# Two-layer graph network with segment softmax, attention heads and layer normalisation

A Trainium2 kernel in raw Bass, and a series of changes to it. Each change is traced through the code, then its result is given.

Layer 0 sorts its work into 52 blocks of 32 steps of 128 edge slots. In each `period`, Pool gathers source rows, the vector engine forms head logits and softmax exponents with scans over `resets`, the tensor engine sums the weighted rows in three bf16 parts, and `scan_steps` carries running sums through `state`, whose columns are copied into `acc`. The sums are then divided, projected and added to the rows of `x` held in `x1`, normalised by the scalar engine and written to a table. Layer 1 gathers pairs of rows for each of 98 tiles, transposes and projects them, applies a four-head softmax in `attend_group`, adds the result to `x1` and normalises again. Every queue runs by itself, and explicit semaphores order all buffers, PSUM banks and transfers.

## The inputs

The reference program's inputs, by name, type and shape:

~~~text
x: float32 [12500, 256]
src: int32 [200000]
dst: int32 [200000]
L0_gnn_U: float32 [4, 256, 16]
L0_gnn_Dmat: float32 [256, 256]
L0_gnn_head_w: float32 [4]
L1_gnn_weight: float32 [256, 256]
L1_gnn_attn_l: float32 [4, 64]
L1_gnn_attn_r: float32 [4, 64]
~~~

## The kernel

This version passes the check below. Parts that the changes do not touch are left out, as marked.

~~~python
from contextlib import ExitStack
import numpy as np
import concourse.bass as bass
from concourse import mybir
from concourse.alu_op_type import AluOpType as ALU
F32 = mybir.dt.float32
I32 = mybir.dt.int32
BF16 = mybir.dt.bfloat16
ACT = mybir.ActivationFunctionType
AX_X = mybir.AxisListType.X
P = 128
N = 12500
E = 200000
D = 256
DC = D // P
K, R = 4, 16
KR = K * R
H, O = 4, 64
HO = H * O
NT = -(-N // P)
ET = -(-E // P)
LASTN = N - (NT - 1) * P
B = 32
S = -(-(ET + NT) // P) * P
SG = S // P
NB = S // B
G = 8
NG = B // G
Q = 4
NSPARE = 4
ZP = 3
AW = KR + K
XW = HO + H
WW = XW + H
NEG = -1e30
PAD = P * (NT + 2)
ETA, LAM, EPS = 0.5, 0.1, 1e-5
T7 = 7
NG7 = NT // T7
HALVES = ((0, 4), (4, T7))
YT = 2
NY = NT // YT
ADDED_BY_PE = (0, 2, 4, 6)
YB = 4
XB = 6
L1_GROUPS = tuple((n, min(n + 7, NT - 7)) for n in range(0, NT - 7, 7)) + ((NT - 7, NT - 3), (NT - 3, NT))
NL1 = len(L1_GROUPS)
SCAN_PARTS = tuple((c, min(c + 6, AW)) for c in range(0, AW, 6))
assert NT % YT == 0 and NY == NB - 3 and G == 2 * Q
assert NG7 // 2 == 7 and NT % (2 * T7) == 0 and S % (2 * B) == 0 and ET + NT <= S and E % P in (0, 64)
def spread(ap, axis, n):
    shape = list(ap.shape)
    shape[axis] = n
    return ap.broadcast_to(shape)
class Count:
    def __init__(self):
        self.base, self.n, self.i, self.per = 0, 0, None, 0
    def loop(self, i, per):
        self.base, self.n, self.i, self.per = self.base + self.n, 0, i, per
    def end(self, trips):
        assert self.n == self.per, (self.n, self.per)
        self.base, self.n, self.i, self.per = self.base + self.per * trips, 0, None, 0
    def next(self):
        self.n += 1
        return self.base + self.n + (self.i * self.per if self.i is not None else 0)
def program(nc, x, src, dst, u, dmat, head_w, weight, attn_l, attn_r, out):
    ctx = ExitStack()
    with ctx:
        def sb(name, shape, dt=F32):
            return ctx.enter_context(nc.sbuf_tensor(name, shape, dt))
        def sem(name):
            return ctx.enter_context(nc.semaphore(name))
        dst_rows = nc.dram_tensor("dst_rows", (S, P), I32).ap()
        src_rows = nc.dram_tensor("src_rows", (S, P), I32).ap()
        reset_rows = nc.dram_tensor("reset_rows", (S, P), F32).ap()
        z_table = nc.dram_tensor("z_table", (NT * P, KR), F32).ap()
        xmz_table = nc.dram_tensor("xmz_table", (NT * P, D), F32).ap()
        x1_table = nc.dram_tensor("x1_table", (NT * P, D), F32).ap()
        arena = sb("arena", [P, NT * D])
        at = [0]
        def part(width):
            a = arena[:, at[0]:at[0] + width]
            at[0] += width
            assert at[0] <= NT * D
            return a
# ... lines 86 to 98 left out
        keeprow = ulast[0:1, :]
        spare = oflat[0:1, 2 * S:3 * S]
        arowf = oflat[0:1, 3 * S:4 * S]
        junk = oflat[:, 2 * S:3 * S]
        dloc = oflat[:, 3 * S:4 * S].rearrange("p (g e) -> p g e", e=P)
        cont = diag.rearrange("p (g e) -> p g e", e=P)
        okrow = ulast.rearrange("p (g e) -> p g e", e=P)
        srcf = junk.rearrange("p (g e) -> p g e", e=P)
        acc = sb("acc", [P, NT + 1 + NSPARE, AW])
        zf = acc[:, :, :].rearrange("p t c -> p (t c)")[:, 0:NT * KR].rearrange("p (t c) -> p t c", c=KR)
        xto = sb("xto", [P, 2, T7, WW])
        xto_flat = xto[:, :, :, :].rearrange("p h t c -> p (h t c)")
        dst_sb = xto_flat[:, 0:S].bitcast(I32).rearrange("p (g e) -> p g e", e=P)
        src_sb = xto_flat[:, S:2 * S].bitcast(I32).rearrange("p (g e) -> p g e", e=P)
        zs_flat = zs.rearrange("p h j c -> p (h j c)")
        dst_step = zs_flat[:, 0:S].bitcast(I32).rearrange("p (g e) -> p g e", e=P)
        src_step = zs_flat[:, S:2 * S].bitcast(I32).rearrange("p (g e) -> p g e", e=P)
        wparts = xto_flat[:, 0:B * ZP * AW // 2].bitcast(BF16).rearrange("p (j s c) -> p j s c", s=ZP, c=AW)
        sslot = sb("sslot", [P, S], I32)
# ... lines 118 to 159 left out
        def xpart(width):
            a = xin_flat[:, xat[0]:xat[0] + width]
            xat[0] += width
            assert xat[0] <= 2 * T7 * D
            return a
        prod = xpart(G * KR).rearrange("p (j c) -> p j c", j=G)
        fwd0, fwd, rev0, rev, xexp, eexp = [xpart(P) for _ in range(6)]
        xTb_flat = xTb[:, :, :, :].rearrange("p h t d -> p (h t d)")
        state = xTb_flat[:, 0:AW * (B + 1)].rearrange("p (c j) -> p c j", c=AW)
        yat = AW * (B + 1)
        resets = xTb_flat[:, yat:yat + 2 * (P + 1)].rearrange("p (h e) -> p h e", h=2)
        yat += 2 * (P + 1)
        logits = xTb_flat[:, yat:yat + 2 * P].rearrange("p (h q) -> p h q", h=2)
        dspace = sb("dspace", [P, 2, YT, D])
        dm, gs = dspace[:, 0], dspace[:, 1]
        gT = dspace[:, :, :, :].rearrange("p h t d -> p h (t d)")
        ur = sb("ur", [P, DC, K, R])
        wur = sb("wur", [P, DC, K, R])
        wx = sb("wx", [P, DC, WW])
        attn = sb("attn", [1, 2 * HO])
        hw = sb("hw", [1, 3, K])
        hsum = sb("hsum", [1, 3])
        mz = sb("mz", [P, DC, D])
        w3 = sb("w3", [KR, D])
        wtmp = gs
# ... lines 185 to 193 left out
        lg = sb("lg", [P, 2, T7, H])
        lmax = sb("lmax", [P, T7, 2])
        tmp = agn[:, 0, :, :]
        xmz_buf = [xto[:, 0, :, 0:D], xto[:, 1, :, 0:D], xin[:, 0], xin[:, 1], xTb[:, 0], xTb[:, 1]]
        psum = [ctx.enter_context(nc.psum_tensor(f"bank{i}", [P, 512], F32)) for i in range(8)]
        sum_ps = psum[0:2]
        tr_ps = [p[:, :].bitcast(BF16) for p in psum[2:4]]
        zd_ps = psum[4:6]
        mid_ps, row_ps = psum[6], psum[7]
        edges_in, u_in, weights_in = sem("edges_in"), sem("u_in"), sem("weights_in")
        rows_out, resets_out = sem("rows_out"), sem("resets_out")
        x_in = [sem(f"x_in{i}") for i in range(2)]
        z_rest = sem("z_rest")
        weights_read = sem("weights_read")
        stats_ready = sem("stats_ready")
        z_out = sem("z_out")
        iotas, consts = sem("iotas"), sem("consts")
        v_step = sem("v_step")
        pads_set, diag_ready, bcast_ready, walk_ready = sem("pads_set"), sem("diag_ready"), sem("bcast_ready"), sem("walk_ready")
# ... lines 213 to 249 left out
        FULL = E // P
        HALF = E - FULL * P
        G12 = (SG - 1) * P
        def rows_of(table, t, n):
            return table[bass.ds(t * P, n * P), :].rearrange("(t p) c -> p t c", p=P)
        def summed_by_dve(n):
            return sum(t % T7 not in ADDED_BY_PE for t in range(n + 1))
        block = ctx.enter_context(nc.Block())
        @block.sync
        def _(sp):
# ... lines 260 to 266 left out
            def load_x(buf, g, signal):
                if type(g) is int and g == NG7 - 1:
                    sp.dma_start(xin[:, buf, 0:T7 - 1, :], rows_of(x, g * T7, T7 - 1)).then_inc(signal[buf], 16)
                    sp.dma_start(xin[0:LASTN, buf, T7 - 1, :], x[N - LASTN:N, :]).then_inc(signal[buf], 16)
                else:
                    sp.dma_start(xin[:, buf, :, :], rows_of(x, g * T7, T7)).then_inc(signal[buf], 16)
# ... lines 273 to 278 left out
            sp.dma_start(wx[:, :, 0:HO], weight.rearrange("(c p) d -> p c d", p=P)).then_inc(weights_in, 16)
            sp.dma_start(attn[0:1, 0:HO], attn_r.rearrange("(a h) o -> a (h o)", a=1)).then_inc(weights_in, 16)
            sp.dma_start(attn[0:1, HO:2 * HO], attn_l.rearrange("(a h) o -> a (h o)", a=1)).then_inc(weights_in, 16)
            sp.dma_start(hw[0:1, 0, :], head_w.rearrange("(a h) -> a h", a=1)).then_inc(weights_in, 16)
            def next_x(g, h):
                sp.wait_ge(xt_ps, T7 * (g + 1))
                load_x(h, g + 2, x_in)
            def z_to_table(g):
                sp.wait_ge(zf_copied, 2 * (g + 1))
                sp.dma_start(rows_of(z_table, g * T7, T7), zf[:, bass.ds(g * T7, T7), :]).then_inc(z_out, 16)
# ... lines 289 to 303 left out
            def load_resets(b, h):
                sp.dma_start(resets[:, h, 0:P], spread(reset_rows[bass.ds(b * B, B), :].rearrange("j (a e) -> j a e", a=1), 1, K)
                             ).then_inc(resets_in[h], 16)
# ... lines 307 to 309 left out
            def load_tiles(n):
                if type(n) is int and n == NY - 1:
                    sp.dma_start(dspace[0:LASTN, 0, YT - 1, :], x[N - LASTN:N, :]).then_inc(x_last_in, 16)
                    sp.wait_ge(x_last_in, 16)
                    sp.dma_start(dspace[:, 0, 0:YT - 1, :], rows_of(x, n * YT, YT - 1)).then_inc(xe_in, 16)
                else:
                    sp.dma_start(dspace[:, 0, :, :], rows_of(x, n * YT, YT)).then_inc(xe_in, 16)
            def turn(b, h, store, load):
                sp.wait_ge(x_ready, b - 1)
# ... lines 319 to 331 left out
            def load_rows(g):
                if g == NG7 - 1:
                    sp.dma_start(x1[:, g * T7:NT - 1, :], rows_of(x, g * T7, T7 - 1)).then_inc(x2_in[g], 16)
                    sp.dma_start(x1[0:LASTN, NT - 1, :], x[N - LASTN:N, :]).then_inc(x2_in[g], 16)
                else:
                    sp.dma_start(x1[:, g * T7:(g + 1) * T7, :], rows_of(x, g * T7, T7)).then_inc(x2_in[g], 16)
            def load_xmz(g):
                sp.dma_start(xmz_buf[g % XB], rows_of(xmz_table, g * T7, T7)).then_inc(xmz_in[g % XB], 16)
            sp.wait_ge(zd_ready, NG * NB)
            for g in range(5):
                load_rows(g)
            sp.wait_ge(xmz_out, 16 * NY)
            sp.wait_ge(sums_ps, (B // Q) * NB)
            for g in range(2):
                load_xmz(g)
            sp.wait_ge(parts_ready, NG * NB)
            for g in range(5, 8):
                load_rows(g)
            sp.wait_ge(scan_done, NB)
            for g in range(2, 4):
                load_xmz(g)
            for g in range(8, NG7):
                load_rows(g)
            sp.wait_ge(state_stored, S)
            for g in range(4, XB):
                load_xmz(g)
# ... lines 358 to 363 left out
            for g, (n0, n1) in enumerate(L1_GROUPS):
                sp.wait_ge(out_ready, g + 1)
                if n1 == NT:
                    sp.dma_start(out[N - LASTN:N, :], x1[0:LASTN, NT - 1, :]).then_inc(out_sent[0], 16)
                    n1 = NT - 1
                sp.dma_start(rows_of(out, n0, n1 - n0), x1[:, n0:n1, :]).then_inc(out_sent[g % 2], 16)
            sp.wait_ge(out_sent[0], 16 * ((NL1 + 1) // 2 + 1))
            sp.wait_ge(out_sent[1], 16 * (NL1 // 2))
            sp.wait_ge(z_out, 16 * NG7)
        @block.gpsimd
        def _(pool):
            nc.gpsimd.iota(iota_i[:, :], [[1, P]], base=0, channel_multiplier=0).then_inc(iotas, 1)
            nc.gpsimd.iota(stepno_i[:, :], [[P, SG]], base=0, channel_multiplier=1).then_inc(iotas, 1)
            pool.wait_ge(iotas, 2)
            nc.gpsimd.iota(arow, [[0, S // NSPARE], [1, NSPARE]], base=NT + 1, channel_multiplier=0).then_inc(iotas, 1)
            pool.wait_ge(walk_ready, 1)
            pool.wait_ge(rows_out, 32)
            for table, tile in ((dst_rows, dst_step), (src_rows, src_step)):
                for g in range(SG):
                    pool.indirect_dma_start(tile[:, g, :], None, table,
                                            bass.IndirectOffsetOnAxis(ap=istep_i[:, g:g + 1], axis=0)).then_inc(tiles_gathered, 16)
            pool.wait_ge(z_out, 16 * NG7)
            def gather_block(h, free):
                for g in range(NG):
                    if free is not None:
                        pool.wait_ge(parts_ready, free + g + 1)
                        nc.gpsimd.nop(nofuse=True)
                    for j in range(g * G, (g + 1) * G):
                        pool.indirect_dma_start(zs[:, h, j, 0:KR], None, z_table,
                                                bass.IndirectOffsetOnAxis(ap=sidx[:, h, j:j + 1], axis=0)).then_inc(gathered[h][g], 16)
            for b in range(2):
                pool.wait_ge(idx_ready, b + 1)
                gather_block(b, None)
            with nc.gpsimd.Fori(1, NB // 2) as i:
                for h in range(2):
                    pool.wait_ge(idx_ready, 2 * i + h + 1)
                    nc.gpsimd.nop(nofuse=True)
                    gather_block(h, (2 * i + h - 2) * NG)
            b = NB - 2
            pool.wait_ge(scan_done, b + 1)
            pool.wait_ge(state_stored, B * b)
            for g in range(NG):
                _, tiles = nc.values_load_multi_w_load_instructions(
                    arow[0:1, b * B + g * G:b * B + (g + 1) * G], engines=[mybir.EngineType.Pool], min_val=0, max_val=NT + NSPARE,
                    skip_runtime_bounds_check_because="the vector engine has clamped the node tile")
                for u in range(g * G, (g + 1) * G):
                    if u >= NSPARE:
                        pool.wait_ge(state_stored, B * b + u - NSPARE + 1)
                    nc.gpsimd.tensor_copy(acc[:, bass.ds(tiles[u % G], 1), :].rearrange("p a c -> p (a c)"), state[:, :, 1 + u]
                                          ).then_inc(state_stored, 1)
            for g in range(NG7):
                pool.wait_ge(rec_ready, 1 if g < 2 else 2)
                a = acc[:, g * T7:(g + 1) * T7, 0:KR].rearrange("p t (k r) -> p t k r", r=R)
                nc.gpsimd.tensor_tensor(a, a, spread(rec[:, g * T7:(g + 1) * T7, :].rearrange("p t (k a) -> p t k a", a=1), 3, R),
                                        ALU.mult).then_inc(agn_ready, 1)
            pool.wait_ge(table_out, 16 * NG7)
            for n in range(NT):
                h, t = n // T7 % 2, n % T7
                if n >= 2 * T7:
                    pool.wait_ge(gT_ps, n - 2 * T7 + 1)
                pool.indirect_dma_start(xin[:, h, t, :], None, x1_table,
                                        bass.IndirectOffsetOnAxis(ap=src1[:, n:n + 1], axis=0)).then_inc(rows_in[h][t], 16)
                pool.indirect_dma_start(xTb[:, h, t, :], None, x1_table,
                                        bass.IndirectOffsetOnAxis(ap=dst1[:, n:n + 1], axis=0)).then_inc(rows_in[h][t], 16)
        @block.vector
        def _(dve):
            vn = Count()
            PERIOD_STEPS = 3 + 9 + 3
            V = nc.vector
            V.memset(dst_sb[:, SG - 1, :], PAD)
            V.memset(src_sb[:, SG - 1, :], 0).then_inc(pads_set, 1)
            V.memset(ones[:, :], 1.0).then_inc(v_step, 1)
            vn.next()
            V.memset(arena[:, at[0]:NT * D], 0.0)
            V.memset(rnext[0:1, P - K:P], 0.0)
            V.memset(backx[0:1, P - K:P], NEG)
            V.memset(z3[:, NT, :, :], 0.0)
            V.memset(carry[0:1, P:P + K], NEG).then_inc(v_step, 1)
            vn.next()
            dve.wait_ge(iotas, 2)
            V.tensor_copy(iota_b[:, :], iota_i[:, :])
            V.tensor_copy(iota_row[:, :], iota_i[:, :]).then_inc(v_step, 1)
            dve.wait_ge(v_step, vn.next())
# ... lines 447 to 459 left out
            dve.wait_ge(v_step, vn.next())
            V.tensor_tensor(lastt[:, :], lastt_i[:, :], stepno[:, :], ALU.add).then_inc(v_step, 1)
            dve.wait_ge(v_step, vn.next())
            for g in range(SG):
# ... lines 464 to 477 left out
            dve.wait_ge(v_step, vn.next())
            V.tensor_scalar(tstep[:, :], tstep[:, :], float(NT), None, ALU.min).then_inc(v_step, 1)
            dve.wait_ge(v_step, vn.next())
            V.tensor_scalar(tneg[:, :], tstep[:, :], -float(P), None, ALU.mult).then_inc(v_step, 1)
            dve.wait_ge(v_step, vn.next())
            dve.wait_ge(weights_in, 16 * 5)
# ... lines 484 to 486 left out
            dve.wait_ge(prep_exp, 1)
            V.tensor_reduce(hsum[0:1, 1:2], hw[0:1, 2, :], AX_X, ALU.add).then_inc(v_step, 1)
            dve.wait_ge(v_step, vn.next())
            V.reciprocal(hsum[0:1, 2:3], hsum[0:1, 1:2]).then_inc(v_step, 1)
            dve.wait_ge(v_step, vn.next())
            V.tensor_scalar(hw[0:1, 1, :], hw[0:1, 2, :], hsum[0:1, 2:3], None, ALU.mult).then_inc(prep_read, 1)
            dve.wait_ge(prep_ps, 1)
            V.tensor_copy(gs[:, :, :].rearrange("p c d -> p (c d)"), psum[4][:, :]).then_inc(prep_read, 1)
            V.tensor_tensor(wur[:, :, :, :].rearrange("p c k r -> p k c r"), ur[:, :, :, :].rearrange("p c k r -> p k c r"),
                            spread(spread(psum[5][:, 0:K].rearrange("p (k a b) -> p k a b", a=1, b=1), 2, DC), 3, R), ALU.mult).then_inc(prep_read, 1)
            dve.wait_ge(tiles_gathered, 32 * SG)
            for g in range(SG):
# ... lines 499 to 586 left out
            for s in range(2):
                for half in range(2):
                    ts = slice(half * NT // 2, (half + 1) * NT // 2)
                    dve.wait_ge(z_parts, 2 * s + half + 1)
                    to = zf[:, ts, :] if s == 0 else z3[:, ts, ZP - 1, :]
                    V.tensor_tensor(to, zf[:, ts, :], z3[:, ts, s, :], ALU.subtract).then_inc(z_rest, 1)
            def copy_indices(b, h):
                V.tensor_copy(didx[:, h, :], dslot[:, bass.ds(b * B, B)]).then_inc(v_step, 1)
                dve.wait_ge(v_step, vn.next())
            def make_onehot(b, h, g, reused):
                if reused and g == 0:
                    dve.wait_ge(sums_ps, (b - 1) * (B // Q))
                for j in range(g * G, (g + 1) * G):
                    last = V.tensor_scalar(onehot[:, h, j, :], iota_b[:, :], didx[:, h, j:j + 1], None, ALU.is_equal)
                last.then_inc(onehot_ready, 1)
            def head_products(b, h, g, uses):
                dve.wait_ge(zd_ready, NG * b + g + 1)
                dve.wait_ge(gathered[h][g], 16 * G * uses)
                V.tensor_tensor(prod[:, :, :], zs[:, h, g * G:(g + 1) * G, 0:KR],
                                zd_ps[g % 2][:, :].rearrange("p (j c) -> p j c", j=G), ALU.mult).then_inc(zd_used, 1)
                dve.wait_ge(zd_used, NG * b + g + 1)
                last = V.tensor_reduce(logits[:, h, g * G * K:(g + 1) * G * K], prod[:, :, :].rearrange("p j (k r) -> p (j k) r", r=R),
                                       AX_X, ALU.add)
                if g == NG - 1:
                    last.then_inc(logits_ready, 1)
                else:
                    last.then_inc(v_step, 1)
                    dve.wait_ge(v_step, vn.next())
            def copy_next_indices(b, h):
                V.tensor_copy(sidx[:, h, :], sslot[:, bass.ds(b * B, B)]).then_inc(idx_ready, 1)
            def by_head(row, k):
                return row.rearrange("a (j k) -> a j k", k=K)[:, :, k]
            def scan_steps(b, first, last=False):
                dve.wait_ge(keep_ready, b + 1)
                for c0, c1, r in ((0, KR, R), (KR, AW, 1)):
                    k1 = keepf[:, c0:c1, 1].rearrange("p (k r) -> p k r", r=r)
                    f = fac[:, :].rearrange("p (k a) -> p k a", a=1)
                    scaled = V.scalar_tensor_tensor(k1, spread(f, 2, r) if r > 1 else f, 1.0, k1, ALU.add, ALU.mult)
                scaled.then_inc(v_step, 1)
                dve.wait_ge(v_step, vn.next())
                dve.wait_ge(sums_copied, (b + 1) * (B // Q))
                if not first:
                    dve.wait_ge(state_stored, B * b)
                for c0, c1 in SCAN_PARTS:
                    part_done = V.tensor_tensor_scan(state[:, c0:c1, :].rearrange("p c j -> p (c j)"), keepf[:, c0:c1, :].rearrange("p c j -> p (c j)"),
                                                     sums[:, c0:c1, :].rearrange("p c j -> p (c j)"), 0.0, ALU.mult, ALU.add)
                part_done.then_inc(scan_done, 1)
                if not last:
                    dve.wait_ge(scan_done, b + 1)
                    V.tensor_copy(sums[:, :, 0], state[:, :, B]).then_inc(v_step, 1)
                    dve.wait_ge(v_step, vn.next())
            def period(b, h, uses, reused=True, more_idx=True, more=True):
                first = type(b) is int and b == 0
                rs = resets[:, h, :]
                rs_rev = rs[:, P:0:-1]
                def next_onehot(g):
                    if more:
                        make_onehot(b + 1, 1 - h, g, reused)
                for g in range(NG):
                    head_products(b, h, g, uses)
                if more_idx:
                    copy_next_indices(b + 2, h)
                dve.wait_ge(resets_in[h], 16 * uses)
                V.tensor_reduce(inmin[:, :], rs[:, 1:P], AX_X, ALU.min)
                dve.wait_ge(lt_ready, b + 1)
                V.tensor_tensor_scan(fwd0, rs[:, 0:P], mid_ps[:, 0:P], NEG, ALU.add, ALU.max).then_inc(ends_ready, 1)
                if more:
                    copy_indices(b + 1, 1 - h)
                next_onehot(0)
# ... lines 656 to 659 left out
                V.tensor_tensor(rmin[0:1, :], rows[0:1, 1, :], rows[0:1, 2, :], ALU.min)
                V.tensor_tensor(rnext[0:1, 0:P - K], rows[0:1, 1, 0:P - K], rows[0:1, 2, K:P], ALU.add).then_inc(v_step, 1)
                dve.wait_ge(v_step, vn.next())
                for k in range(K):
# ... lines 664 to 669 left out
                dve.wait_ge(v_step, vn.next())
                V.tensor_tensor_scan(fwd, rs[:, 0:P], mid_ps[:, 0:P], ccol[:, :], ALU.add, ALU.max).then_inc(v_step, 1)
                dve.wait_ge(v_step, vn.next())
                V.tensor_tensor_scan(rev0[:, ::-1], rs_rev, fwd[:, ::-1], NEG, ALU.add, ALU.max).then_inc(heads_ready, 1)
                next_onehot(2)
                dve.wait_ge(heads_row, b + 1)
# ... lines 676 to 679 left out
                dve.wait_ge(v_step, vn.next())
                V.tensor_tensor(backx[0:1, 0:P - K], back[0:1, K:P], rows[0:1, 2, K:P], ALU.add).then_inc(back_ready, 1)
                V.tensor_tensor(ratio[0:1, 0, :], carry[0:1, 0:K], rows[0:1, 2, 0:K], ALU.add).then_inc(v_step, 1)
                next_onehot(3)
                dve.wait_ge(v_step, vn.next())
                V.tensor_tensor(ratio[0:1, 0, :], ratio[0:1, 0, :], back[0:1, 0:K], ALU.subtract)
                dve.wait_ge(back_col, b + 1)
                V.tensor_copy(dcol[:, :], row_ps[:, 385:386]).then_inc(v_step, 1)
                dve.wait_ge(v_step, vn.next())
                V.tensor_tensor_scan(rev[:, ::-1], rs_rev, fwd[:, ::-1], dcol[:, :], ALU.add, ALU.max).then_inc(v_step, 1)
                dve.wait_ge(v_step, vn.next())
                V.tensor_tensor(xexp, mid_ps[:, 0:P], rev, ALU.subtract).then_inc(x_ready, 1)
                if not first:
                    scan_steps(b - 1, type(b) is int and b == 1)
                dve.wait_ge(et_ready, b + 1)
                V.tensor_copy(zs[:, h, :, KR:AW], mid_ps[:, 0:P].rearrange("p (j k) -> p j k", k=K)).then_inc(weights_read, 1)
                dve.wait_ge(weights_read, b + 1)
                for g in range(NG):
                    z = zs[:, h, g * G:(g + 1) * G, 0:KR].rearrange("p j (k r) -> p j k r", r=R)
                    w = spread(zs[:, h, g * G:(g + 1) * G, KR:AW].rearrange("p j (k a) -> p j k a", a=1), 3, R)
                    V.tensor_tensor(z, z, w, ALU.mult).then_inc(weighted, 1)
                dve.wait_ge(scale_ready, b + 1)
                V.tensor_scalar(fac[:, :], row_ps[:, 386:386 + K], 1.0, first_col[:, h:h + 1], ALU.subtract, ALU.mult).then_inc(v_step, 1)
                dve.wait_ge(v_step, vn.next())
                for s, rounded, left in ((0, hi_ready, rest_ready), (1, mid_ready, parts_ready)):
                    for g in range(NG):
                        js = slice(g * G, (g + 1) * G)
                        dve.wait_ge(rounded, NG * b + g + 1)
                        V.tensor_tensor(zs[:, h, js, :] if s == 0 else wparts[:, js, ZP - 1, :], zs[:, h, js, :], wparts[:, js, s, :],
                                        ALU.subtract).then_inc(left, 1)
# ... lines 710 to 724 left out
            for t0, t1 in ((0, 2 * T7), (2 * T7, NT)):
                V.tensor_scalar(rec[:, t0:t1, :], acc[:, t0:t1, KR:AW], 1e-16, None, ALU.add).then_inc(v_step, 1)
                dve.wait_ge(v_step, vn.next())
                V.reciprocal(rec[:, t0:t1, :], rec[:, t0:t1, :]).then_inc(rec_ready, 1)
            def inverse_variance(h, m, ready):
                V.tensor_scalar(rstd[:, h, 0:m, 2], mv[:, h, 0:m, 1], EPS, None, ALU.add).then_inc(v_step, 1)
                dve.wait_ge(v_step, vn.next())
                V.reciprocal(rstd[:, h, 0:m, 2], rstd[:, h, 0:m, 2]).then_inc(ready, 1)
            def norm_bias(h, m, g, rooted, ready):
                dve.wait_ge(rooted, g + 1)
                V.scalar_tensor_tensor(rstd[:, h, 0:m, 1], mv[:, h, 0:m, 0], -1.0, rstd[:, h, 0:m, 0], ALU.mult, ALU.mult).then_inc(ready, 1)
            def row(n):
                return x1[:, n, :]
            def add_rows(n):
                g, t = n // T7, n % T7
                summed = psum[2 + n % YB][:, 0:D] if t in ADDED_BY_PE else xmz_buf[g % XB][:, t, :]
                return V.scalar_tensor_tensor(row(n), summed, 0.0, row(n), ALU.max, ALU.add)
            added = 0
            for k in range(NT + 6):
                if k < NT:
# ... lines 745 to 749 left out
                    if t not in ADDED_BY_PE:
                        b = xmz_buf[g % XB][:, t, :]
                        V.tensor_tensor(b, psum[2 + k % YB][:, 0:D], b, ALU.add).then_inc(y_summed, 1)
                if 1 <= k <= NT:
                    n = k - 1
# ... lines 755 to 779 left out
            def attend_group(g, n0, n1):
                h, m = g % 2, n1 - n0
                z = lg[:, h, 0:m, :]
                rowsg = xto[:, h, 0:m, 0:HO].rearrange("p t (h o) -> p t h o", h=H)
                dve.wait_ge(xt1_copied, n1)
                V.scalar_tensor_tensor(z, xto[:, h, 0:m, HO:XW], 0.01, xto[:, h, 0:m, HO:XW], ALU.mult, ALU.max).then_inc(v_step, 1)
                dve.wait_ge(v_step, vn.next())
                V.tensor_reduce(lmax[:, 0:m, 0:1], z, AX_X, ALU.max).then_inc(v_step, 1)
                dve.wait_ge(v_step, vn.next())
                V.tensor_tensor(z, z, spread(lmax[:, 0:m, 0:1], 2, H), ALU.subtract).then_inc(lg_ready, 1)
                dve.wait_ge(lg_exp, g + 1)
                V.tensor_reduce(lmax[:, 0:m, 0:1], z, AX_X, ALU.add).then_inc(v_step, 1)
                dve.wait_ge(v_step, vn.next())
                V.reciprocal(lmax[:, 0:m, 1:2], lmax[:, 0:m, 0:1]).then_inc(v_step, 1)
                dve.wait_ge(v_step, vn.next())
                V.tensor_tensor(z, z, spread(lmax[:, 0:m, 1:2], 2, H), ALU.mult).then_inc(v_step, 1)
                dve.wait_ge(v_step, vn.next())
                for t0 in range(0, m, 2):
                    ts = slice(t0, min(t0 + 2, m))
                    last = V.tensor_tensor(rowsg[:, ts], rowsg[:, ts], spread(z[:, ts, :].rearrange("p t (h a) -> p t h a", a=1), 3, O), ALU.mult)
                last.then_inc(v_step, 1)
                dve.wait_ge(v_step, vn.next())
                V.tensor_reduce(tmp[:, 0:m, :], rowsg.rearrange("p t h o -> p t o h"), AX_X, ALU.add).then_inc(xt_used, 1)
                dve.wait_ge(xt_used, g + 1)
                y = x1[:, n0:n1, :].rearrange("p t (h o) -> p t h o", h=H)
                for t0 in range(0, m, 2):
                    ts = slice(t0, min(t0 + 2, m))
                    last = V.tensor_tensor(y[:, ts], y[:, ts], spread(tmp[:, ts, :].rearrange("p t (a o) -> p t a o", a=1), 2, H), ALU.add)
                last.then_inc(v_step, 1)
                dve.wait_ge(v_step, vn.next())
                V.nop(nofuse=True)
                for t in range(m):
                    last = V.bn_stats(stats[:, t, :], row(n0 + t))
                last.then_inc(v_step, 1)
                dve.wait_ge(v_step, vn.next())
                V.nop(nofuse=True)
                for t in range(m):
                    last = V.bn_aggr(mv[:, h, t, :], stats[:, t, :])
# ... lines 818 to 827 left out
        def _(pe):
            T = nc.tensor
            def steps_of(b, g):
                _, tiles = nc.values_load_multi_w_load_instructions(
                    trow[0:1, bass.ds(b * B + g * G, G)], engines=[mybir.EngineType.PE], min_val=0, max_val=NT,
                    skip_runtime_bounds_check_because="the vector engine has clamped the node tile")
                return tiles
# ... lines 835 to 839 left out
            def transpose_x(h, t, r):
                for c in range(DC):
                    last = T.transpose(psum[r][:, c * P:(c + 1) * P], xin[:, h, t, c * P:(c + 1) * P], ident[:, :])
                last.then_inc(xt_ps, 1)
# ... lines 844 to 852 left out
            def turn_half(g, q):
# ... lines 854 to 858 left out
                last.then_inc(zf_ps, 1)
            def project(i, first, last_one, between=None):
                for h in range(2):
                    if h == 1 and between is not None:
                        between()
                    g = 2 * i + h
                    pe.wait_ge(x_in[h], 16 * (i + 1) + (16 if last_one and h == 1 else 0))
                    for t in range(T7):
                        if t >= 2 or not (first and h == 0):
# ... lines 868 to 897 left out
            def transpose_table(n, table):
                pe.wait_ge(tab_read, n + 1)
                for g in range(SG):
                    last = T.transpose(psum[4 + g // 4][:, (g % 4) * P:(g % 4 + 1) * P], table[:, g, :], ident[:, :])
                last.then_inc(tab_ps, 1)
# ... lines 903 to 913 left out
            def tiles_by_step():
                pe.wait_ge(tab_read, 3)
                for g in range(SG):
                    last = T.matmul(psum[4 + g // 4][0:1, (g % 4) * P:(g % 4 + 1) * P], tstep[:, g:g + 1], ident[:, :], start=True, stop=True)
                last.then_inc(tab_ps, 1)
# ... lines 919 to 959 left out
            def period(b, h, more=True, dense=True):
                def next_transposes(g):
                    if more:
                        transpose_onehots(b + 1, 1 - h, g)
# ... lines 964 to 995 left out
                pe.wait_ge(e_ready, b + 1)
                T.transpose(mid_ps[:, 0:P], eexp, ident[:, :]).then_inc(et_ready, 1)
                pe.wait_ge(ratio_ready, b + 1)
                T.matmul(row_ps[:, 386:386 + K], ones[0:1, :], ratio[0:1, 1, :], start=True, stop=True).then_inc(scale_ready, 1)
# ... lines 1000 to 1048 left out
                    if t == ADDED_BY_PE[0]:
                        pe.wait_ge(xmz_in[g % XB], 16 * (g // XB + 1))
                    last = T.matmul(psum[2 + n % YB][:, 0:D], ident[:, :], xmz_buf[g % XB][:, t, :], start=False, stop=True)
                last.then_inc(y_ps, 1)
                if t == 0 and 1 <= g < NG7 - 1:
                    transpose_sums(g + 1)
            def transpose_rows(n):
                h, t = n // T7 % 2, n % T7
                pe.wait_ge(rows_in[h][t], 32 * (n // (2 * T7) + 1))
                if n >= 2:
                    pe.wait_ge(gT_ready, n - 1)
                for a, rows_of_tile in enumerate((xin, xTb)):
                    for c in range(DC):
                        last = T.transpose(psum[n % 2][:, (a * DC + c) * P:(a * DC + c + 1) * P], rows_of_tile[:, h, t, c * P:(c + 1) * P], ident[:, :])
                last.then_inc(gT_ps, 1)
            def project_rows(n):
                if n >= YB:
                    pe.wait_ge(xt1_copied, n - YB + 1)
                pe.wait_ge(gT_ready, n + 1)
                to = psum[2 + n % YB]
                for c in range(DC):
                    T.matmul(to[:, 0:XW], gT[:, n % 2, (DC + c) * P:(DC + c + 1) * P], wx[:, c, 0:XW], start=(c == 0), stop=False)
                for c in range(DC):
                    last = T.matmul(to[:, HO:XW], gT[:, n % 2, c * P:(c + 1) * P], wx[:, c, XW:WW], start=False, stop=(c == DC - 1))
                last.then_inc(xt1_ps, 1)
            for n in range(NT + 1):
                if n < NT:
                    transpose_rows(n)
                if n >= 1:
                    project_rows(n - 1)
        @block.scalar
        def _(act):
            A = nc.scalar
            def copy_zT(g, q):
                t0, t1 = HALVES[q]
                act.wait_ge(zT_ps, 2 * g + q + 1)
                if not (type(g) is int and g == 0):
                    act.wait_ge(zf_ps, 2 * g + q - 1)
                A.activation(zT[:, t0 * P:t1 * P], psum[2 + q][0:KR, 0:(t1 - t0) * P], ACT.Copy).then_inc(zT_copied, 1)
            def copy_z(g, q):
                t0, t1 = HALVES[q]
                act.wait_ge(zf_ps, 2 * g + q + 1)
                A.activation(zf[:, bass.ds(g * T7 + t0, t1 - t0), :].rearrange("p t c -> p (t c)"), psum[2 + q][:, 0:(t1 - t0) * KR],
                             ACT.Copy).then_inc(zf_copied, 1)
            def project(i, first):
                for h in range(2):
                    g = 2 * i + h
                    for t in range(T7):
                        act.wait_ge(xt_ps, T7 * g + t + 1)
                        A.activation(xTb[:, h, t, :], psum[(h + t) % 2][:, 0:D], ACT.Copy).then_inc(xt_copied, 1)
                        if not (first and h == 0):
                            if t == 1:
# ... lines 1101 to 1117 left out
            for s in range(2):
                for half in range(2):
# ... lines 1120 to 1122 left out
                    else:
                        act.wait_ge(zf_copied, 2 * NG7)
                    A.activation(z3[:, ts, s, :], zf[:, ts, :], ACT.Copy).then_inc(z_parts, 1)
            def store_states(b, g):
                _, tiles = nc.values_load_multi_w_load_instructions(
# ... lines 1128 to 1145 left out
            def copy_keeps(b):
                A.activation(keepf[:, :, 1:B + 1], spread(keep[:, bass.ds(b * B, B)].rearrange("p (a j) -> p a j", a=1), 1, AW),
                             ACT.Copy).then_inc(keep_ready, 1)
# ... lines 1149 to 1160 left out
            def period(b, h, more=True, dense=True):
# ... lines 1162 to 1181 left out
                if dense:
                    act.wait_ge(xmz_ps, b)
                    if not (type(b) is int and b == 1):
                        act.wait_ge(xmz_out, 16 * (b - 1))
                    A.activation(xmz, zd_ps[1][:, :], ACT.Copy, bias=-ETA * LAM).then_inc(xmz_copied, 1)
                if not first:
                    act.wait_ge(sums_ps, (B // Q) * b)
                for s, made, rounded in ((0, weighted, hi_ready), (1, rest_ready, mid_ready)):
                    for g in range(NG):
                        js = slice(g * G, (g + 1) * G)
                        act.wait_ge(made, NG * b + g + 1)
                        A.activation(wparts[:, js, s, :], zs[:, h, js, :], ACT.Copy).then_inc(rounded, 1)
                copy_sums(b, first, not more)
                if not first and more:
# ... lines 1196 to 1209 left out
            def root(g, h, m, variance, ready):
                act.wait_ge(variance, g + 1)
                A.activation(rstd[:, h, 0:m, 0], rstd[:, h, 0:m, 2], ACT.Sqrt).then_inc(ready, 1)
            def copy_sums_T(g):
                if g >= 2:
                    act.wait_ge(y_ps, (g - 1) * T7)
                for q in range(2):
                    act.wait_ge(aT_ps, 2 * g + q + 1)
                    n = 4 if q == 0 else T7 - 4
                    A.activation(aT[g % 2][:, q * 4 * P:(q * 4 + n) * P], psum[q][0:KR, 0:n * P], ACT.Copy).then_inc(aT_ready, 1)
            def norm_row(n, h, t):
                return A.activation(x1[:, n, :], x1[:, n, :], ACT.Identity, bias=rstd[:, h, t, 1:2], scale=rstd[:, h, t, 0:1])
            copy_sums_T(0)
            copy_sums_T(1)
            for g in range(NG7):
                if g + 2 < NG7:
                    copy_sums_T(g + 2)
                root(g, g % 2, T7, var_ready, rstd_ready)
                act.wait_ge(nb_ready, g + 1)
                for t in range(T7):
                    norm_row(g * T7 + t, g % 2, t).then_inc(x1_ready, 1)
            def copy_rows_T(n):
                act.wait_ge(gT_ps, n + 1)
                if n >= 2:
                    act.wait_ge(xt1_ps, n - 1)
                A.activation(gT[:, n % 2, :], psum[n % 2][:, :], ACT.Copy).then_inc(gT_ready, 1)
            def copy_xt(n, g, n0):
                act.wait_ge(xt1_ps, n + 1)
                if n == n0 and g >= 2:
                    act.wait_ge(xt_used, g - 1)
                A.activation(xto[:, g % 2, n - n0, 0:XW], psum[2 + n % YB][:, 0:XW], ACT.Copy).then_inc(xt1_copied, 1)
            def exp_logits(g, n0, n1):
                act.wait_ge(lg_ready, g + 1)
                z = lg[:, g % 2, 0:n1 - n0, :]
                A.activation(z, z, ACT.Exp).then_inc(lg_exp, 1)
            def finish_group(g, n0, n1):
                root(g, g % 2, n1 - n0, var2_ready, rstd2_ready)
                act.wait_ge(nb2_ready, g + 1)
                for n in range(n0, n1):
                    last = norm_row(n, g % 2, n - n0)
                last.then_inc(out_ready, 1)
            copy_rows_T(0)
            for g, (n0, n1) in enumerate(L1_GROUPS):
                for n in range(n0, n1):
                    if n + 1 < NT:
                        copy_rows_T(n + 1)
                    copy_xt(n, g, n0)
                    if g >= 1 and n == n0:
                        exp_logits(g - 1, *L1_GROUPS[g - 1])
                    if g >= 1 and n == min(n0 + 5, n1 - 1):
                        finish_group(g - 1, *L1_GROUPS[g - 1])
            exp_logits(NL1 - 1, *L1_GROUPS[-1])
            finish_group(NL1 - 1, *L1_GROUPS[-1])
_INS = ["x", "src", "dst", "L0_gnn_U", "L0_gnn_Dmat", "L0_gnn_head_w", "L1_gnn_weight", "L1_gnn_attn_l", "L1_gnn_attn_r"]
def kernel(**inputs):
    import concourse.bacc as bacc
    from concourse.bass_utils import run_bass_kernel_spmd
    nc = bacc.Bacc("TRN2", target_bir_lowering=False, num_devices=1)
    arrays, args = {}, []
    for name in _INS:
        a = np.ascontiguousarray(inputs[name])
        arrays[f"in_{name}"] = a
        args.append(nc.dram_tensor(f"in_{name}", a.shape, mybir.dt.from_np(a.dtype), kind="ExternalInput").ap())
    out = nc.dram_tensor("out_0", (N, D), F32, kind="ExternalOutput").ap()
# ... lines 1274 to 1277 left out
~~~

## The check

Each version is built for the chip and then run in the instruction-level simulator with its race detector on. The run must end, and the outputs must be finite and agree with the reference within bounds. A version can fail by a data race (a PSUM bank conflict among them), a semaphore race, a deadlock, NaN or inf, wrong values, a read of memory that it has not written, or a refusal by the build. The simulator fills memory that was never written with NaN and refuses most reads of bytes that still belong to an earlier tile.

## Change 1, to the kernel above

~~~diff
--- before.py
+++ after.py
@@ -643,6 +643,8 @@
                     if more:
                         make_onehot(b + 1, 1 - h, g, reused)
                 for g in range(NG):
+                    if not more and g == NG - 1:
+                        scan_steps(b - 1, False)
                     head_products(b, h, g, uses)
                 if more_idx:
                     copy_next_indices(b + 2, h)
~~~

The change makes the last `period` call `scan_steps(b - 1, False)` before its final `head_products`, leaving the later call under `if not first` as printed. Two things are to be checked: whether `keepf[:, :, 1]`, `sums[:, :, 0]` and `scan_done` are each updated exactly once per block, and whether the `keep_ready`, `sums_copied` and `state_stored` waits at the earlier position can be met there.

In the last `period`, b = 51, the new line runs `scan_steps(b - 1, False)` for block 50 after three of the four `head_products`. The call after `xexp` stands under `if not first:`, which does not test `more`, so block 50 is scanned again. Each call multiplies `keepf[:, :, 1]` by `fac` plus 1, rewrites `state`, raises `scan_done` and reseeds `sums[:, :, 0]`. All three updates happen twice.

Both calls ask for `keep_ready` 51, `sums_copied` 408 and `state_stored` 1600. What lets the first call pass still holds at the second, so none of these waits delays it.

The first call lifts `scan_done` from 50 to 51, and `pool.wait_ge(scan_done, b + 1)` with b = 50 lets Pool copy `state[:, :, 1 + u]` into `acc` for 32 values of u. Pool starts at `state_stored` 1600, so its increments lie above that count. The second scan writes `state`, a view of `xTb`, at 1600, and no line puts it after Pool's reads. The doubled factor only spoils values that this racing write produces.

Verdict: it fails with a data race.

Result: the version failed with a data race.

~~~text
RaceCondition: Single-core race (core 0)
WRITE(xTb) without proper synchronization with prior op READ(xTb) which is Pool instruction #1730, but this WRITE is only synchronized with Pool instructions through #8.
Prior Instruction I-1204 :  PL TensorCopy out=[dt.float32@acc_set:R[Pool_tmp_1209][[7004, 128], [1, 68]]] in=[dt.float32@xTb_set+32:[[3584, 128], [33, 68]]]  update:S[state_stored]++1
Current Instruction I-3075 : DVE TensorScalarPtr wait:S[state_stored]>=1600 out=[dt.float32@xTb_set:[[3584, 128], [1, 198]]] in=[dt.float32@xin_set:[[3584, 128], [1, 198]], 0, dt.float32@arena_set+22752:[[25088, 128], [1, 198]]] op0=AluOpType.mult reverse0=False op1=AluOpType.add reverse1=False apply_transpose=False is_tensor_scalar_addr=False is_scalar_tensor_tensor=True is_tensor_tensor_scan=True negate_second_output=False 
~~~

## Change 2, to the kernel above

~~~diff
--- before.py
+++ after.py
@@ -802,10 +802,7 @@
                 V.tensor_reduce(tmp[:, 0:m, :], rowsg.rearrange("p t h o -> p t o h"), AX_X, ALU.add).then_inc(xt_used, 1)
                 dve.wait_ge(xt_used, g + 1)
                 y = x1[:, n0:n1, :].rearrange("p t (h o) -> p t h o", h=H)
-                for t0 in range(0, m, 2):
-                    ts = slice(t0, min(t0 + 2, m))
-                    last = V.tensor_tensor(y[:, ts], y[:, ts], spread(tmp[:, ts, :].rearrange("p t (a o) -> p t a o", a=1), 2, H), ALU.add)
-                last.then_inc(v_step, 1)
+                V.tensor_tensor(y, y, spread(tmp[:, 0:m, :].rearrange("p t (a o) -> p t a o", a=1), 2, H), ALU.add).then_inc(v_step, 1)
                 dve.wait_ge(v_step, vn.next())
                 V.nop(nofuse=True)
                 for t in range(m):
~~~

The change replaces the loop that adds `tmp` to `y` two tiles at a time with one `tensor_tensor` over all `m` tiles. Two things are to be checked: whether the access patterns of `y` and the spread `tmp` fit one instruction and pair the same elements, and whether `v_step` still rises by the one step that `vn.next()` expects before `bn_stats` reads `x1`.

`y` is `x1[:, n0:n1, :]` split into h = 4 and o = 64, so its free sizes are m, 4 and 64. The spread `tmp[:, 0:m, :]` has the same sizes, with step 0 along h. The loop's slices had the same three free dimensions, with 2 or 1 in place of m, and the Trainium skill (DVE: scalar operands, raw-bit mode, write accounting and state across instructions) lists the layout `s3s3d3_tt` as three 3-D patterns. With m equal to 7, 4 or 3, element (t, h, o) of `y` meets (t, o) of `tmp`, as in the loop. The output and the first input are one and the same pattern.

The loop attached `then_inc(v_step, 1)` to its last instruction only, and the single instruction attaches one. `vn.next()` is called once behind it, so the wait asks for exactly this increment, and `bn_stats` on `row(n0 + t)` starts after the whole sum. `tmp` is complete beforehand, because `dve.wait_ge(xt_used, g + 1)` still stands between the reduction and the addition.

Verdict: it passes the check.

Result: the version passed the check.

## Change 3, to the kernel above

~~~diff
--- before.py
+++ after.py
@@ -338,6 +338,7 @@
             def load_xmz(g):
                 sp.dma_start(xmz_buf[g % XB], rows_of(xmz_table, g * T7, T7)).then_inc(xmz_in[g % XB], 16)
             sp.wait_ge(zd_ready, NG * NB)
+            sp.wait_ge(logits_ready, NB)
             for g in range(5):
                 load_rows(g)
             sp.wait_ge(xmz_out, 16 * NY)
@@ -689,7 +690,7 @@
                 V.tensor_tensor_scan(rev[:, ::-1], rs_rev, fwd[:, ::-1], dcol[:, :], ALU.add, ALU.max).then_inc(v_step, 1)
                 dve.wait_ge(v_step, vn.next())
                 V.tensor_tensor(xexp, mid_ps[:, 0:P], rev, ALU.subtract).then_inc(x_ready, 1)
-                if not first:
+                if not first and more:
                     scan_steps(b - 1, type(b) is int and b == 1)
                 dve.wait_ge(et_ready, b + 1)
                 V.tensor_copy(zs[:, h, :, KR:AW], mid_ps[:, 0:P].rearrange("p (j k) -> p j k", k=K)).then_inc(weights_read, 1)
~~~

The change adds a wait on `logits_ready` before the first `load_rows` calls and skips the `scan_steps(b - 1, ...)` call in the last `period`. Two things are to be checked: whether block `NB - 2` is still scanned so that `scan_done` reaches every awaited count, and whether `logits_ready` reaches `NB` without needing a DMA queued behind the new wait.

Each `scan_steps` call raises `scan_done` once, and `sp.wait_ge(scan_done, NB)` asks for 52, one per block. Periods 1 to 50 scan blocks 0 to 49, which makes 50. In the last `period`, `more` is false, so block 50 is skipped and only block 51's scan is left on the vector queue.

That scan first waits for `keep_ready` 52, which `copy_keeps(51)` on the scalar engine raises. `copy_keeps` writes `keepf[:, :, 1:B + 1]`, the one buffer from which block 50 has to be scanned, so it has to be held until `scan_done` is 51. The count stays at 50: its next increment stands behind the vector engine's own wait on `keep_ready`. Each engine waits for the other, and Pool stops at `pool.wait_ge(scan_done, b + 1)` with b = 50.

`logits_ready` rises once per `period`, in `head_products` at g = 3, so it reaches 52 ahead of the skipped call. It needs `zd_ready` and Pool's gathers and no SP load behind the new wait, so that wait passes.

Verdict: it deadlocks.

Result: the version deadlocked.

~~~text
DeadlockException: Deadlock detected!
simulate(): machine quiescent with 8 timeline(s) still parked — deadlock:
  Core 0: ACT waits for DVE, DVE waits for ACT.
  The program has branches, so an instruction said to be still to come may never run.
  Core 0: ACT is stuck at I-14876 (Activation, kernel.py:1148): scan_done (Sem171) is 50 and must be >= 51. DVE I-3092 (TensorScalarPtr, kernel.py:632) would add 1, but comes 14 instructions after I-3076, where DVE is stuck.
  Core 0: DVE is stuck at I-3076 (TensorScalarPtr, kernel.py:625): keep_ready (Sem170) is 51 and must be >= 52. ACT I-14876 (Activation, kernel.py:1148) would add 1, but ACT is stuck at it.
[cut]
~~~

## Change 4, to the kernel above

~~~diff
--- before.py
+++ after.py
@@ -338,6 +338,7 @@
             def load_xmz(g):
                 sp.dma_start(xmz_buf[g % XB], rows_of(xmz_table, g * T7, T7)).then_inc(xmz_in[g % XB], 16)
             sp.wait_ge(zd_ready, NG * NB)
+            sp.wait_ge(logits_ready, NB)
             for g in range(5):
                 load_rows(g)
             sp.wait_ge(xmz_out, 16 * NY)
@@ -643,6 +644,8 @@
                     if more:
                         make_onehot(b + 1, 1 - h, g, reused)
                 for g in range(NG):
+                    if not more and g == NG - 1:
+                        scan_steps(b - 1, False)
                     head_products(b, h, g, uses)
                 if more_idx:
                     copy_next_indices(b + 2, h)
~~~

The change adds a wait on `logits_ready` before the first `load_rows` calls and a `scan_steps(b - 1, False)` call before the last `head_products` of the last `period`. Two things are to be checked: whether `logits_ready` reaches `NB` without needing a DMA behind that wait, and whether each block is scanned once, with one update of `keepf`, `sums` and `scan_done`.

`head_products` raises `logits_ready` at `g == NG - 1`, once in each of 52 periods. Before the last raise, the vector engine needs `zd_ready` 208, Pool's gathers into `zs` and, for the new call, `keep_ready` 51, `sums_copied` 408 and `state_stored` 1600. The SP transfers behind the new wait are `load_rows` and `load_xmz`, which raise `x2_in` and `xmz_in`, and then stores of finished rows. None of the needed counts comes from them, so this wait closes no circle.

With b = 51 and `more` false, the new call scans block 50, and the call under `if not first:` scans it again. The first raises `scan_done` to 51. Pool, waiting for 51, then copies `state[:, :, 1 + u]` to `acc` 32 times, each copy adding to `state_stored` above 1600.

The second call asks `state_stored` for no more than 1600, so it rewrites `state` in `xTb` with nothing that places it after these reads: a data race. `keepf[:, :, 1]` is also scaled twice and `sums[:, :, 0]` already reseeded, but that shows only in the values the racing write produces.

Verdict: it fails with a data race.

Result: the version failed with a data race.

~~~text
RaceCondition: Single-core race (core 0)
WRITE(xTb) without proper synchronization with prior op READ(xTb) which is Pool instruction #1730, but this WRITE is only synchronized with Pool instructions through #8.
Prior Instruction I-1205 :  PL TensorCopy out=[dt.float32@acc_set:R[Pool_tmp_1210][[7004, 128], [1, 68]]] in=[dt.float32@xTb_set+32:[[3584, 128], [33, 68]]]  update:S[state_stored]++1
Current Instruction I-3076 : DVE TensorScalarPtr wait:S[state_stored]>=1600 out=[dt.float32@xTb_set:[[3584, 128], [1, 198]]] in=[dt.float32@xin_set:[[3584, 128], [1, 198]], 0, dt.float32@arena_set+22752:[[25088, 128], [1, 198]]] op0=AluOpType.mult reverse0=False op1=AluOpType.add reverse1=False apply_transpose=False is_tensor_scalar_addr=False is_scalar_tensor_tensor=True is_tensor_tensor_scan=True negate_second_output=False 
~~~

## Change 5, to the kernel above

~~~diff
--- before.py
+++ after.py
@@ -42,6 +42,7 @@
 NY = NT // YT
 ADDED_BY_PE = (0, 2, 4, 6)
 YB = 4
+GB = 4
 XB = 6
 L1_GROUPS = tuple((n, min(n + 7, NT - 7)) for n in range(0, NT - 7, 7)) + ((NT - 7, NT - 3), (NT - 3, NT))
 NL1 = len(L1_GROUPS)
@@ -105,6 +106,7 @@
         okrow = ulast.rearrange("p (g e) -> p g e", e=P)
         srcf = junk.rearrange("p (g e) -> p g e", e=P)
         acc = sb("acc", [P, NT + 1 + NSPARE, AW])
+        gT = acc[:, :, :].rearrange("p t c -> p (t c)")[:, 0:GB * 512].rearrange("p (r d) -> p r d", r=GB)
         zf = acc[:, :, :].rearrange("p t c -> p (t c)")[:, 0:NT * KR].rearrange("p (t c) -> p t c", c=KR)
         xto = sb("xto", [P, 2, T7, WW])
         xto_flat = xto[:, :, :, :].rearrange("p h t c -> p (h t c)")
@@ -172,7 +174,6 @@
         logits = xTb_flat[:, yat:yat + 2 * P].rearrange("p (h q) -> p h q", h=2)
         dspace = sb("dspace", [P, 2, YT, D])
         dm, gs = dspace[:, 0], dspace[:, 1]
-        gT = dspace[:, :, :, :].rearrange("p h t d -> p h (t d)")
         ur = sb("ur", [P, DC, K, R])
         wur = sb("wur", [P, DC, K, R])
         wx = sb("wx", [P, DC, WW])
@@ -200,6 +201,7 @@
         tr_ps = [p[:, :].bitcast(BF16) for p in psum[2:4]]
         zd_ps = psum[4:6]
         mid_ps, row_ps = psum[6], psum[7]
+        gT_bank = [psum[0], psum[1], psum[6], psum[7]]
         edges_in, u_in, weights_in = sem("edges_in"), sem("u_in"), sem("weights_in")
         rows_out, resets_out = sem("rows_out"), sem("resets_out")
         x_in = [sem(f"x_in{i}") for i in range(2)]
@@ -1055,11 +1057,11 @@
             def transpose_rows(n):
                 h, t = n // T7 % 2, n % T7
                 pe.wait_ge(rows_in[h][t], 32 * (n // (2 * T7) + 1))
-                if n >= 2:
-                    pe.wait_ge(gT_ready, n - 1)
+                if n >= GB:
+                    pe.wait_ge(gT_ready, n - GB + 1)
                 for a, rows_of_tile in enumerate((xin, xTb)):
                     for c in range(DC):
-                        last = T.transpose(psum[n % 2][:, (a * DC + c) * P:(a * DC + c + 1) * P], rows_of_tile[:, h, t, c * P:(c + 1) * P], ident[:, :])
+                        last = T.transpose(gT_bank[n % GB][:, (a * DC + c) * P:(a * DC + c + 1) * P], rows_of_tile[:, h, t, c * P:(c + 1) * P], ident[:, :])
                 last.then_inc(gT_ps, 1)
             def project_rows(n):
                 if n >= YB:
@@ -1067,15 +1069,15 @@
                 pe.wait_ge(gT_ready, n + 1)
                 to = psum[2 + n % YB]
                 for c in range(DC):
-                    T.matmul(to[:, 0:XW], gT[:, n % 2, (DC + c) * P:(DC + c + 1) * P], wx[:, c, 0:XW], start=(c == 0), stop=False)
+                    T.matmul(to[:, 0:XW], gT[:, n % GB, (DC + c) * P:(DC + c + 1) * P], wx[:, c, 0:XW], start=(c == 0), stop=False)
                 for c in range(DC):
-                    last = T.matmul(to[:, HO:XW], gT[:, n % 2, c * P:(c + 1) * P], wx[:, c, XW:WW], start=False, stop=(c == DC - 1))
+                    last = T.matmul(to[:, HO:XW], gT[:, n % GB, c * P:(c + 1) * P], wx[:, c, XW:WW], start=False, stop=(c == DC - 1))
                 last.then_inc(xt1_ps, 1)
-            for n in range(NT + 1):
+            for n in range(NT + GB - 1):
                 if n < NT:
                     transpose_rows(n)
-                if n >= 1:
-                    project_rows(n - 1)
+                if n >= GB - 1:
+                    project_rows(n - GB + 1)
         @block.scalar
         def _(act):
             A = nc.scalar
@@ -1230,9 +1232,9 @@
                     norm_row(g * T7 + t, g % 2, t).then_inc(x1_ready, 1)
             def copy_rows_T(n):
                 act.wait_ge(gT_ps, n + 1)
-                if n >= 2:
-                    act.wait_ge(xt1_ps, n - 1)
-                A.activation(gT[:, n % 2, :], psum[n % 2][:, :], ACT.Copy).then_inc(gT_ready, 1)
+                if n >= GB:
+                    act.wait_ge(xt1_ps, n - GB + 1)
+                A.activation(gT[:, n % GB, :], gT_bank[n % GB][:, :], ACT.Copy).then_inc(gT_ready, 1)
             def copy_xt(n, g, n0):
                 act.wait_ge(xt1_ps, n + 1)
                 if n == n0 and g >= 2:
@@ -1248,15 +1250,16 @@
                 for n in range(n0, n1):
                     last = norm_row(n, g % 2, n - n0)
                 last.then_inc(out_ready, 1)
-            copy_rows_T(0)
+            for n in range(GB - 1):
+                copy_rows_T(n)
             for g, (n0, n1) in enumerate(L1_GROUPS):
                 for n in range(n0, n1):
-                    if n + 1 < NT:
-                        copy_rows_T(n + 1)
+                    if n + GB - 1 < NT:
+                        copy_rows_T(n + GB - 1)
                     copy_xt(n, g, n0)
                     if g >= 1 and n == n0:
                         exp_logits(g - 1, *L1_GROUPS[g - 1])
-                    if g >= 1 and n == min(n0 + 5, n1 - 1):
+                    if g >= 1 and n == n1 - 1:
                         finish_group(g - 1, *L1_GROUPS[g - 1])
             exp_logits(NL1 - 1, *L1_GROUPS[-1])
             finish_group(NL1 - 1, *L1_GROUPS[-1])
~~~

The change moves `gT` into `acc`, deepens its rotation and that of its PSUM banks from two to four, and moves `finish_group` to each group's last tile. Two things are to be checked: whether all reads of the `acc` columns under `gT` finish before `copy_rows_T(0)` writes them, and whether the `gT_ps`, `gT_ready` and `xt1_ps` waits protect every `gT_bank` and `gT` slot without a cycle.

`gT` covers the first 4 × 512 = 2048 columns of `acc`: tiles 0 to 29 and 8 columns of tile 30. The vector engine reads `acc[:, t0:t1, KR:AW]` before `rec_ready` 2, Pool's in-place multiply follows `rec_ready`, and the transposes of the sums follow that. `copy_sums_T(13)` waits for `aT_ps` 28, the last of them, and stands ahead of `copy_rows_T(0)`. The latter also waits for `gT_ps` 1, whose rows Pool gathers only after `table_out` 224.

`transpose_rows(n)` waits for `gT_ready` n − 3, so copy n − 4 has emptied its bank. `copy_rows_T(n)` waits for `gT_ps` n + 1, and for `xt1_ps` n − 3, so `project_rows(n - 4)` has read its slot. Banks 0, 1, 6 and 7 are disjoint from `psum[2 + n % YB]`, and their layer 0 readers on the vector and scalar queues precede the normalised rows that `table_out` 224 covers.

Copy n + 3 needs transpose n + 3 and projection n − 1. These need copies up to n − 1 and `copy_xt` up to n − 5, all earlier on the scalar queue, so no cycle forms. `finish_group` moves one tile later in full groups, still ahead of the next group.

Verdict: it passes the check.

Result: the version passed the check.

## Change 6, to the kernel above

~~~diff
--- before.py
+++ after.py
@@ -345,7 +345,7 @@
             for g in range(2):
                 load_xmz(g)
             sp.wait_ge(parts_ready, NG * NB)
-            for g in range(5, 8):
+            for g in range(6, 8):
                 load_rows(g)
             sp.wait_ge(scan_done, NB)
             for g in range(2, 4):
~~~

The change starts the second loop of `load_rows` calls at group 6 instead of group 5. Two things are to be checked: whether `x2_in[5]` still reaches every count that is awaited on it, and whether `x1[:, 5 * T7:6 * T7, :]` holds the matching rows of `x` when `add_rows` reads it.

`load_rows` is now called for groups 0 to 4, then 6 and 7, then 8 to 13. `x2_in[g]` is raised only inside `load_rows(g)`, by 16 for a full group, so `x2_in[5]` stays at 0. Each group has its own semaphore, and the increments of the other groups cannot stand in for it.

Group 5 is tiles 35 to 41, rows 4480 to 5375 of `x`. `add_rows(n)` adds the sum to `row(n)`, which is `x1[:, n, :]`, and `load_rows(5)` is what puts `x` there. `add_rows(35)` has to be preceded by a count of 16 on `x2_in[5]`. The vector engine stops there, and no queue holds an instruction that adds to that semaphore.

The other queues stop in turn. `var_ready` for group 5 never comes, so the scalar engine cannot pass `root` for it, and `x1_ready` stays short of 98. Pool's `pool.wait_ge(table_out, 16 * NG7)` asks for 224, all 14 groups. Without Pool's gathers `transpose_rows(0)` gets no `rows_in`, and the run deadlocks.

Verdict: it deadlocks.

Result: the version deadlocked.

~~~text
DeadlockException: Deadlock detected!
simulate(): machine quiescent with 13 timeline(s) still parked — deadlock:
  The program has branches, so an instruction said to be still to come may never run.
  Core 0: DVE is stuck at I-3453 (EventSemaphore, just before kernel.py:741): x2_in5 (Sem194) is 0 and must be >= 16. Nothing found on this core adds to it.
  Core 0: PL is stuck at I-1240 (RegisterMove, just before kernel.py:424): table_out (Sem214) is 64 and must be >= 224. SP I-299 (DMACopy, kernel.py:363) would add 16, but SP is stuck at it; 9 more instructions would add to it.
  Core 0: SP is stuck at I-299 (DMACopy, kernel.py:363): x1_ready (Sem213) is 28 and must
~~~

## Change 7, to the kernel above

~~~diff
--- before.py
+++ after.py
@@ -689,7 +689,7 @@
                 V.tensor_tensor_scan(rev[:, ::-1], rs_rev, fwd[:, ::-1], dcol[:, :], ALU.add, ALU.max).then_inc(v_step, 1)
                 dve.wait_ge(v_step, vn.next())
                 V.tensor_tensor(xexp, mid_ps[:, 0:P], rev, ALU.subtract).then_inc(x_ready, 1)
-                if not first:
+                if not first and more:
                     scan_steps(b - 1, type(b) is int and b == 1)
                 dve.wait_ge(et_ready, b + 1)
                 V.tensor_copy(zs[:, h, :, KR:AW], mid_ps[:, 0:P].rearrange("p (j k) -> p j k", k=K)).then_inc(weights_read, 1)
~~~

The change makes the `scan_steps(b - 1, ...)` call after `xexp` conditional on `more`, so the last `period` omits it. Two things are to be checked: whether block `NB - 2` is still scanned so that `scan_done` reaches the counts awaited by the sync and gpsimd queues, and whether `sums[:, :, 0]` holds that block's final state before block `NB - 1` is scanned.

`scan_steps` raises `scan_done` once per call, and the call after `xexp` in `period` serves block b − 1. Periods 1 to 50 bring the count to 50. In the last one `not first and more` is false, so block NB − 2 = 50 gets no scan. Pool's `pool.wait_ge(scan_done, b + 1)` asks for 51 at b = 50, and `sp.wait_ge(scan_done, NB)` asks for 52. With only block 51's scan left, 52 is out of reach.

`sums[:, :, 0]` is written at the end of `scan_steps` from `state[:, :, B]`. Without block 50's call it keeps the final state of block 49, so block 51 would start from a wrong state.

That scan never runs. It opens with a wait for `keep_ready` 52, raised by `copy_keeps(51)`. `copy_keeps` overwrites `keepf[:, :, 1:B + 1]`, which block 50's scan has to have read, so the scalar engine has to hold it for `scan_done` 51. The count is 50, and its next increment stands behind the vector engine's wait for `keep_ready`. Each engine waits for the other.

Verdict: it deadlocks.

Result: the version deadlocked.

~~~text
DeadlockException: Deadlock detected!
simulate(): machine quiescent with 8 timeline(s) still parked — deadlock:
  Core 0: ACT waits for DVE, DVE waits for ACT.
  The program has branches, so an instruction said to be still to come may never run.
  Core 0: ACT is stuck at I-14875 (Activation, kernel.py:1147): scan_done (Sem171) is 50 and must be >= 51. DVE I-3091 (TensorScalarPtr, kernel.py:631) would add 1, but comes 14 instructions after I-3075, where DVE is stuck.
  Core 0: DVE is stuck at I-3075 (TensorScalarPtr, kernel.py:624): keep_ready (Sem170) is 51 and must be >= 52. ACT I-14875 (Activation, kernel.py:1147) would add 1, but ACT is stuck at it.
[cut]
~~~

## Change 8, on top of change 2

~~~diff
--- before.py
+++ after.py
@@ -40,7 +40,7 @@
 HALVES = ((0, 4), (4, T7))
 YT = 2
 NY = NT // YT
-ADDED_BY_PE = (0, 2, 4, 6)
+ADDED_BY_PE = (0, 2, 4, 5, 6)
 YB = 4
 XB = 6
 L1_GROUPS = tuple((n, min(n + 7, NT - 7)) for n in range(0, NT - 7, 7)) + ((NT - 7, NT - 3), (NT - 3, NT))
@@ -434,7 +434,6 @@
             V.memset(src_sb[:, SG - 1, :], 0).then_inc(pads_set, 1)
             V.memset(ones[:, :], 1.0).then_inc(v_step, 1)
             vn.next()
-            V.memset(arena[:, at[0]:NT * D], 0.0)
             V.memset(rnext[0:1, P - K:P], 0.0)
             V.memset(backx[0:1, P - K:P], NEG)
             V.memset(z3[:, NT, :, :], 0.0)
@@ -794,10 +793,7 @@
                 dve.wait_ge(v_step, vn.next())
                 V.tensor_tensor(z, z, spread(lmax[:, 0:m, 1:2], 2, H), ALU.mult).then_inc(v_step, 1)
                 dve.wait_ge(v_step, vn.next())
-                for t0 in range(0, m, 2):
-                    ts = slice(t0, min(t0 + 2, m))
-                    last = V.tensor_tensor(rowsg[:, ts], rowsg[:, ts], spread(z[:, ts, :].rearrange("p t (h a) -> p t h a", a=1), 3, O), ALU.mult)
-                last.then_inc(v_step, 1)
+                V.tensor_tensor(rowsg, rowsg, spread(z.rearrange("p t (h a) -> p t h a", a=1), 3, O), ALU.mult).then_inc(v_step, 1)
                 dve.wait_ge(v_step, vn.next())
                 V.tensor_reduce(tmp[:, 0:m, :], rowsg.rearrange("p t h o -> p t o h"), AX_X, ALU.add).then_inc(xt_used, 1)
                 dve.wait_ge(xt_used, g + 1)
~~~

The change adds tile 5 to `ADDED_BY_PE`, removes the memset of the `arena` tail, and merges the `rowsg` multiplications into one `tensor_tensor`. Two things are to be checked: whether every element of `arena[:, at[0]:NT * D]` that is later read has been written first, and whether the counts from `y_summed`, `y_ps` and `summed_by_dve` agree on which engine adds each tile.

`arena` has NT * D = 25088 columns, the 98 tiles of 256 that `x1` indexes. The range `at[0]:NT * D` lies past the last `part`, so no part's use writes it, and it ends with the last column of tile 97. `load_rows(13)` fills that tile only as `x1[0:LASTN, NT - 1, :]`, with LASTN = 12500 − 97 × 128 = 84. Before `add_rows`, partitions 84 to 127 of the tail had one writer, the removed memset. `add_rows(97)` reads `row(97)`, all 128 partitions of `x1[:, 97, :]`, and so reads memory never written. Those partitions hold no node, and the final store takes only `x1[0:LASTN, NT - 1, :]`, so what breaks is the rule on unwritten memory, not a row of `out`.

`summed_by_dve` counts tiles whose `t % T7` is outside the tuple, now 2 per group. The `y_summed` increment and `add_rows` test the same tuple, and `y_ps` still rises once per tile. `ADDED_BY_PE[0]` is still 0, so the `xmz_in` wait keeps its place. These counts agree.

Verdict: it reads memory that it has not written, or goes out of bounds.

Result: the version read memory that it had not written, or went out of bounds.

~~~text
RuntimeError: Attempt to read data for sbuf tensor arena (id: 6) accessed memory that's partially uninitialized
~~~
